# A change to a kernel

A Trainium2 kernel in raw Bass. Each change is traced through the code before it is run; then its result is given, and at the end why.

## The inputs

From the reference program:

~~~python
kernel_name = 'mk_perceiver_d2_seqx_r4_9baca3'
~~~

The reference program's inputs, by name, type and shape:

~~~text
x: float32 [1, 128, 256]
ctx_1024: float32 [1, 12544, 256]
mask_BxSxS2_bf1: bool [1, 128, 12544]
L0_xattn_Wq: float32 [256, 256]
L0_xattn_Wkv: float32 [256, 512]
L0_xattn_Wo: float32 [256, 256]
L0_attn_Wq: float32 [256, 768]
L0_attn_Wk: float32 [256, 768]
L0_attn_Wv: float32 [256, 1536]
L0_attn_Wg: float32 [256, 1536]
L0_attn_Wo: float32 [1536, 256]
L0_attn_conv_q: float32 [768, 4]
L0_attn_conv_k: float32 [768, 4]
L0_attn_conv_v: float32 [1536, 4]
L0_attn_Wgk: float32 [256, 12]
L0_attn_Wb: float32 [256, 12]
L0_attn_b_b: float32 [12]
L0_attn_A_log: float32 [12]
L0_attn_dt_bias: float32 [12]
L0_attn_g_norm_weight: float32 [128]
L0_ffn_router_w: float32 [8, 256]
L0_ffn_router_b: float32 [8]
L0_ffn_expert_w: float32 [8, 256, 256]
L0_ffn_expert_b: float32 [8, 256]
L1_xattn_Wq: float32 [256, 256]
L1_xattn_bq: float32 [256]
L1_xattn_Wk: float32 [256, 256]
L1_xattn_bk: float32 [256]
L1_xattn_Wv: float32 [256, 256]
L1_xattn_bv: float32 [256]
L1_attn_Wqkv: float32 [768, 256]
L1_attn_Wout: float32 [256, 256]
L1_attn_Wgate: float32 [256, 256]
L1_attn_bgate: float32 [256]
L1_attn_decay_param: float32 [16]
L1_ffn_Wg: float32 [256, 8]
L1_ffn_bg: float32 [8]
L1_ffn_We: float32 [8, 256, 256]
L1_ffn_be: float32 [8, 256]
~~~

## The kernel

This version passes the check below. Parts that the changes do not touch are left out, as marked.

~~~python
from contextlib import ExitStack
import concourse.bass as bass
from concourse import mybir
F32 = mybir.dt.float32
BF16 = mybir.dt.bfloat16
U8 = mybir.dt.uint8
ALU = mybir.AluOpType
ACT = mybir.ActivationFunctionType
AX = mybir.AxisListType
P = 128
D = 256
DC = D // P
M = 12544
CT = 7
CH = CT * P
# ... lines 16 to 18 left out
HCH = CH // 2
NCH = M // CH
# ... lines 21 to 26 left out
H1, D1 = 16, 16
S1 = D1 ** -0.5
# ... lines 29 to 32 left out
KROWS = NJ * D1
KONES = KROWS + 3
VW = H1 * (D1 + 1) + D1 - 1
# ... lines 36 to 39 left out
TAPS = 4
# ... lines 41 to 46 left out
def build(nc, a, out):
# ... lines 48 to 50 left out
    def S(name):
        if name not in sems:
            sems[name] = nc.alloc_semaphore(name)
        return sems[name]
    def renew(keep):
# ... lines 56 to 58 left out
        with nc.Block() as block:
            @block.gpsimd
            def _(pool):
                pool.nop()
    def some(value):
        return not (isinstance(value, int) and value <= 0)
# ... lines 65 to 69 left out
    def wcols(w, c=DC):
        return w.rearrange("(c p) n -> p c n", c=c)
    def sb(st, name, shape, dt=F32):
        return st.enter_context(nc.sbuf_tensor(name, shape, dt))
# ... lines 74 to 79 left out
    with ctx:
        psum = ctx.enter_context(nc.psum_tensor("bank", [P, 8, 512], F32))
        bank = [psum[:, i, :] for i in range(8)]
# ... lines 83 to 85 left out
        ident = sb(keep, "ident", [P, P])
# ... lines 87 to 92 left out
        half = sb(keep, "half", [P, 2])
# ... lines 94 to 112 left out
        def ln_pe(pe, tag, b):
            pe.wait_ge(S(tag + "_xn"), 1)
            for k in range(DC):
                ins = pe.transpose(bank[b][:, k * P:(k + 1) * P], xn[:, k * P:(k + 1) * P], ident[:])
            ins.then_inc(S(tag + "_xnT"), 1)
        def ln_act(act, tag, b):
            act.wait_ge(S(tag + "_xnT"), 1)
            act.copy(hT[:].rearrange("p k t -> p (k t)"), bank[b][:, 0:D]).then_inc(S(tag + "_hT"), 1)
# ... lines 121 to 132 left out
        def load_later_weights(eng, part):
            def get(dst, src):
                eng.dma_start(dst, src).then_inc(S("gw_in"), 16)
            if part == 0:
                get(Wc[:, :, 0:KB * P], wcols(a["L0_attn_Wq"]))
                get(Wc[:, :, KB * P:2 * KB * P], wcols(a["L0_attn_Wk"]))
            elif part == 1:
                get(Wc[:, :, 2 * KB * P:], wcols(a["L0_attn_Wv"]))
            elif part == 2:
                get(Wg[:], wcols(a["L0_attn_Wg"]))
            elif part == 3:
                get(Wo[:], wcols(a["L0_attn_Wo"], NH))
            elif part == 4:
                get(Wgb[:, :, 0:NH], wcols(a["L0_attn_Wgk"]))
                get(Wgb[:, :, NH:], wcols(a["L0_attn_Wb"]))
            elif part == 5:
                get(convw[:, 0:KB], wcols(a["L0_attn_conv_q"], KB))
                get(convw[:, KB:2 * KB], wcols(a["L0_attn_conv_k"], KB))
                get(convw[:, 2 * KB:], wcols(a["L0_attn_conv_v"], VB))
            elif part == 6:
                get(gbias[:, 0:NH], a["L0_attn_dt_bias"].partition_broadcast(P))
                get(gbias[:, NH:], a["L0_attn_b_b"].partition_broadcast(P))
                get(nA[:], a["L0_attn_A_log"].partition_broadcast(P))
                get(gnw[:], a["L0_attn_g_norm_weight"].partition_broadcast(P))
            elif part == 7:
                eng.dma_start(ew[:], a["L0_ffn_expert_w"].rearrange("e (c p) d -> p (e c) d", p=P)
                              ).then_inc(S("ew0_in"), 16)
        GW_LOADS = 14
        WEIGHT_PARTS = 8
        xa = ExitStack()
        Wo0 = sb(xa, "Wo0", [P, DC, D])
        run0 = sb(xa, "run0", [P, 2, H0])
        acc0 = sb(xa, "acc0", [P, H0, D0 + 1])
        o0 = sb(xa, "o0", [P, D])
        oT0 = sb(xa, "oT0", [P, DC, P])
# ... lines 168 to 179 stand in the diff
        mask0 = sb(l0, "mask0", [P, 2, CH], U8)
        pen0 = sb(l0, "pen0", [P, CH], BF16)
        gate0 = sb(l0, "gate0", [P, 2])
        sc0 = sb(l0, "sc0", [P, 2, H0, CH])
        mx0 = sb(l0, "mx0", [P, H0, 2])
        top0 = sb(l0, "top0", [P, H0])
        neg0 = sb(l0, "neg0", [P, H0])
        dm0 = sb(l0, "dm0", [P, 2, H0])
        f0 = sb(l0, "f0", [P, 2, H0])
        den0 = sb(l0, "den0", [P, 2, H0, 2])
        pT0 = sb(l0, "pT0", [P, 2, H0 * P])
        ots0 = sb(l0, "ots0", [P, H0 // 2 * P])
        v1s = sb(l0, "v1s", [P, 2, CT, VW])
        kf = sb(l0, "kf", [P, 2, HW[0]])
        kt3 = [sb(l0, f"kt3{half}", [P, 3, DC, HW[half]], BF16) for half in range(2)]
        raw1 = v0[:, 1].rearrange("p t h d -> p (t h d)")[:, 0:3 * DC * D].rearrange("p (w c d) -> p w c d", w=3, c=DC)
        kscr = [nc.dram_tensor(f"kscr{half}", (NCH, NJ, P, DC, HW[half]), BF16).ap() for half in range(2)]
# ... lines 197 to 211 stand in the diff
                pool.memset(mhalf[:], -0.5).then_inc(S("mhalf"), 1)
                pool.wait_ge(S("mhalf"), 1)
                pool.memset(ident[:], 0.0).then_inc(S("ident"), 1)
                pool.wait_ge(S("ident"), nth("ident"))
                pool.affine_select(out=ident[:], in_=ident[:], compare_op=ALU.not_equal, fill=1.0, base=0,
                                              pattern=[[-1, P]], channel_multiplier=1).then_inc(S("ident"), 1)
                pool.wait_ge(S("ident"), nth("ident"))
                ln_pool(pool, "ln0")
                pool.memset(acc0[:], 0.0).then_inc(S("acc0"), 1)
                pool.memset(run0[:], LOWEST).then_inc(S("run0_lowest"), 1)
                v = v1s[:].rearrange("p s t w -> p (s t) w")
                pool.memset(v[:, :, 0:H1 * (D1 + 1)].rearrange("p t (h d) -> p t h d", h=H1)[:, :, :, D1],
                            1.0).then_inc(S("v1_ones"), 1)
                pool.memset(v[:, :, H1 * (D1 + 1):], 0.0).then_inc(S("v1_ones"), 1)
            @block.vector
            def _(dve):
                dve.wait_ge(S("x_in"), 16)
                ln_dve(dve, "ln0")
                dve.wait_ge(S("q0_psum"), 1)
                dve.tensor_scalar(q0[:].rearrange("p b q -> p (b q)"), bank[1][:, 0:D], S0, None,
                                  ALU.mult).then_inc(S("q0"), 1)
            @block.tensor
            def _(pe):
                pe.wait_ge(S("ident"), 2)
                ln_pe(pe, "ln0", 0)
                pe.wait_ge(S("ln0_hT"), 1)
                pe.wait_ge(S("wq0_in"), 16)
                for b in range(DC):
                    for k in range(DC):
                        ins = pe.matmul(bank[1][:, b * P:(b + 1) * P], Wq0[:, k, b * P:(b + 1) * P], hT[:, k, :],
                                        start=(k == 0), stop=(k == DC - 1))
# ... lines 243 to 251 stand in the diff
        ALL0 = tuple(op for before, after in PLAN0 for op in before + after)
        PRO0 = ALL0[0:8] + ("W0",) + ALL0[8:]
        KVO = tuple(op for op in ALL0 if op[0] in "KJV")
        NKV = len(KVO)
        def kv_bank(op, s):
            return KV[(s + KVO.index(op)) % 2]
        def kv_done(op, c):
            return NKV * c + KVO.index(op) + 1
        def steps(eng, step, last):
            step(0, 0, 0)
            with eng.Fori(0, (NCH - 2) // 2) as i:
                step(i * 2 + 1, 1, i)
                step(i * 2 + 2, 0, i + 1)
            last(NCH - 1, 1, (NCH - 2) // 2)
        with nc.Block() as block:
            @block.gpsimd
            def _(pool):
                pool.tensor_copy(identb[:], ident[:]).then_inc(S("identb"), 1)
                pool.wait_ge(S("identb"), nth("identb"))
                pool.memset(onesb[:], 1.0).then_inc(S("onesb"), 1)
                pool.wait_ge(S("onesb"), nth("onesb"))
                pool.memset(tri[:], 1.0).then_inc(S("tri"), 1)
                pool.wait_ge(S("tri"), nth("tri"))
                pool.affine_select(out=tri[:], in_=tri[:], compare_op=ALU.is_ge, fill=0.0, base=0,
                                              pattern=[[1, P]], channel_multiplier=-1).then_inc(S("tri"), 1)
                pool.wait_ge(S("tri"), nth("tri"))
                pool.memset(below[:], 1.0).then_inc(S("below"), 1)
                pool.wait_ge(S("below"), nth("below"))
                pool.affine_select(out=below[:], in_=below[:], compare_op=ALU.is_gt, fill=0.0, base=0,
                                              pattern=[[-1, P]], channel_multiplier=1).then_inc(S("below"), 1)
                pool.wait_ge(S("below"), nth("below"))
                pool.memset(level[:], 0.0).then_inc(S("masks"), 1)
                pool.wait_ge(S("masks"), nth("masks"))
                for n, z in enumerate(LEVELS[:-1]):
                    v = level[:, n].rearrange("p (b u) -> p b u", u=2 * z)
                    v = v[:, :, 0:z] if n else v[:, :, z:2 * z]
                    nb = P // (2 * z)
                    first = -z if n else 0
                    pool.memset(v, 1.0 if n else -1.0).then_inc(S("masks"), 1)
                    pool.wait_ge(S("masks"), nth("masks"))
                    pool.affine_select(out=v, in_=v, compare_op=ALU.is_ge, fill=0.0, base=first,
                                                  pattern=[[-2 * z, nb], [0, z]], channel_multiplier=1).then_inc(S("masks"), 1)
                    pool.wait_ge(S("masks"), nth("masks"))
                    pool.affine_select(out=v, in_=v, compare_op=ALU.is_ge, fill=0.0, base=z - 1 - first,
                                                  pattern=[[2 * z, nb], [0, z]], channel_multiplier=-1).then_inc(S("masks"), 1)
                    pool.wait_ge(S("masks"), nth("masks"))
                pool.memset(half[:], 0.0).then_inc(S("masks"), 1)
                pool.wait_ge(S("masks"), nth("masks"))
                for e in range(2):
                    pool.memset(half[e * DK:(e + 1) * DK, e:e + 1], 1.0).then_inc(S("masks"), 1)
                    pool.wait_ge(S("masks"), nth("masks"))
                def parts(c, k):
                    half, b = k // 2, k % 2
                    kh, f = kt3[half], kf[:, k % 2, 0:HW[half]]
                    pool.wait_ge(S("kvread0"), kv_done(f"J{k}", c))
                    if b == 0:
                        if some(48 * c):
                            pool.wait_ge(S(f"kscr{half}"), 48 * c)
                    pool.tensor_copy(kh[:, 0, b], f).then_inc(S("k11"), 1)
                    pool.wait_ge(S("k11"), 4 * c + k + 1)
                    pool.tensor_tensor(kh[:, 1, b], f, kh[:, 0, b], ALU.subtract).then_inc(S("k21"), 1)
                    pool.wait_ge(S("k21"), 4 * c + k + 1)
                    pool.tensor_tensor(f, f, kh[:, 0, b], ALU.subtract).then_inc(S("kr1"), 1)
                    pool.wait_ge(S("kr1"), 4 * c + k + 1)
                    pool.tensor_tensor(kh[:, 2, b], f, kh[:, 1, b], ALU.subtract).then_inc(S("k31"), 1)
                for c in range(NCH):
                    for k in range(4):
                        parts(c, k)
            @block.sync
# ... lines 321 to 328 stand in the diff
                def store_keys(c, half):
                    sp.wait_ge(S("k31"), 4 * c + 2 * half + 2)
                    for j, n in K_RUNS:
                        sp.dma_start(kscr[half][c, j:j + n].rearrange("k p b m -> p k (b m)"),
                                     kt3[half][:, 0:n].rearrange("p k b m -> p k (b m)")).then_inc(S(f"kscr{half}"), 16)
                def store_values(c):
                    sp.wait_ge(S("kvread0"), kv_done("V6", c))
# ... lines 336 to 350 stand in the diff
                    store_keys(c, 0)
                    store_values(c)
                    store_keys(c, 1)
                    if c + 2 < NCH:
                        load(c + 2, c % 2)
                    if c < WEIGHT_PARTS:
                        load_later_weights(sp, c)
                for half in range(2):
                    sp.wait_ge(S(f"kscr{half}"), 48 * NCH)
                    sp.wait_ge(S(f"vscr_{half}"), 16 * NCH // 2)
            @block.tensor
            def _(pe):
                def kv_free(op, c):
                    i = KVO.index(op)
                    if some(NKV * c + i - 1):
# ... lines 366 to 387 stand in the diff
                            ins = pe.matmul(bank[kv_bank(op, s)][:, 0:HCH], Wk0[:, i, b * P:(b + 1) * P],
# ... lines 389 to 405 stand in the diff
                                            ctxT0[:, i, HO[half]:HO[half] + HW[half]], start=(i == 0), stop=(i == DC - 1))
                        ins.then_inc(S("kv0"), 1)
                    elif op[0] == "S":
                        if isinstance(c, int) and c == 0:
# ... lines 410 to 418 stand in the diff
                                  kT0[r, h // 2, half * HCH:(half + 1) * HCH],
# ... lines 420 to 426 stand in the diff
                                            Wv01[:, i].rearrange("p w o -> p (w o)"),
                                            start=(i == 0), stop=(i == DC - 1))
                        ins.then_inc(S("kv0"), 1)
                def turn_exps(c, s, t):
                    pe.wait_ge(S("exp0"), 8 * c + (4 if (t + 1) * P <= HCH else 8))
                    if some(CT * c + t - 1):
                        pe.wait_ge(S("pT0"), CT * c + t - 1)
                    for h in range(H0):
                        ins = pe.transpose(bank[PT[(s + t) % 2]][:, h * P:(h + 1) * P],
                                           sc0[:, s, h, t * P:(t + 1) * P], ident[:])
                    ins.then_inc(S("pt0"), 1)
                def values(c, s, t):
                    pe.wait_ge(S("pT0"), CT * c + t + 1)
                    if t == 0:
                        if some(c):
                            pe.wait_ge(S("ots0"), c)
                    pe.wait_ge(S("kvread0"), kv_done(f"V{t}", c))
                    for h in range(H0):
                        ins = pe.matmul(bank[OT][h % 2 * D0:(h % 2 + 1) * D0, h // 2 * P:(h // 2 + 1) * P],
                                        v0[:, s, t, h, :], pT0[:, (s + t) % 2, h * P:(h + 1) * P],
                                        start=(t == 0 and h < 2), stop=(t == CT - 1), skip_group_check=True)
                    ins.then_inc(S("pv0"), 1)
                def turn(c):
                    pe.wait_ge(S("ots0"), c + 1)
                    pe.wait_ge(S("acc0"), 4 * c + 1)
                    for j in range(H0 // 2):
                        ins = pe.transpose(bank[OB][:, j * P:(j + 1) * P], ots0[:, j * P:(j + 1) * P], ident[:])
                    ins.then_inc(S("ob0"), 1)
                for op in PRO0:
                    side(op, 0, 0, 0)
                def step(c, s, n, ahead=True):
                    turn_exps(c, s, 0)
                    if not (isinstance(c, int) and c == 0):
                        turn(c - 1)
                    for t in range(CT):
                        if t + 1 < CT:
                            turn_exps(c, s, t + 1)
                        for op in PLAN0[t][0] if ahead else ():
                            side(op, c + 1, 1 - s, n + s)
                        values(c, s, t)
                        for op in PLAN0[t][1] if ahead else ():
                            side(op, c + 1, 1 - s, n + s)
                steps(pe, step, lambda c, s, n: step(c, s, n, False))
                turn(NCH - 1)
            @block.vector
            def _(dve):
# ... lines 473 to 484 stand in the diff
                        if k == 0:
                            dve.wait_ge(S("pen0"), c + 1)
                            if some(CT * (c - 1)):
                                dve.wait_ge(S("pt0"), CT * (c - 1))
                        dve.memset(gate0[:, k % 2:k % 2 + 1], 0.0)
                        dve.tensor_tensor_reduce(out=sc0[:, s, h, half * HCH:(half + 1) * HCH],
                                                 in0=bank[SX[k % 2]][:, 0:HCH],
# ... lines 492 to 497 stand in the diff
                            dve.wait_ge(S("exp0"), 8 * c)
                        dve.tensor_scalar(neg0[:], run0[:, s], -1.0, None, ALU.mult).then_inc(S("neg0"), 1)
                        if some(c - 1):
                            dve.wait_ge(S("f0"), c - 1)
                        dve.tensor_tensor(dm0[:, s], run0[:, 1 - s], run0[:, s], ALU.subtract).then_inc(S("dm0"), 1)
                def read_out(c):
                    dve.wait_ge(S("pv0"), CT * (c + 1))
                    dve.wait_ge(S("acc0"), 4 * c + 1)
                    dve.tensor_copy(ots0[:], bank[OT][:, 0:H0 // 2 * P]).then_inc(S("ots0"), 1)
                def rescale(c, s):
                    dve.wait_ge(S("acc0"), 4 * c + 1)
                    dve.wait_ge(S("f0"), c + 1)
                    dve.tensor_tensor(acc0[:], acc0[:], bc(f0[:, s, :], 2, [P, H0, D0 + 1]), ALU.mult).then_inc(S("acc0"), 1)
                    for half in range(2):
                        dve.wait_ge(S("acc0"), 4 * c + 2 + half)
                        dve.tensor_tensor(acc0[:, :, D0], acc0[:, :, D0], den0[:, s, :, half],
                                          ALU.add).then_inc(S("acc0"), 1)
                    dve.wait_ge(S("ob0"), c + 1)
                    dve.tensor_tensor(acc0[:, :, 0:D0], acc0[:, :, 0:D0],
                                      bank[OB][:, 0:D].rearrange("p (h d) -> p h d", h=H0),
                                      ALU.add).then_inc(S("acc0"), 1)
                def penalty(c, s, n):
                    dve.wait_ge(S(f"mask0_{s}"), 16 * n + 16)
                    if some(8 * c):
                        dve.wait_ge(S("smread0"), 8 * c)
                    dve.tensor_scalar(pen0[:], mask0[:, s], MASKED, -MASKED, ALU.mult,
                                      ALU.add).then_inc(S("pen0"), 1)
                penalty(0, 0, 0)
                for op in PRO0:
                    side(op, 0, 0, 0)
                def step(c, s, n):
                    if not (isinstance(c, int) and c == 0):
                        read_out(c - 1)
                    for op in ALL0:
                        side(op, c + 1, 1 - s, n + s)
                        if op == "T1":
                            penalty(c + 1, 1 - s, n + s)
                        if op == "T2" and not (isinstance(c, int) and c == 0):
                            rescale(c - 1, 1 - s)
                def last(c, s, n):
                    read_out(c - 1)
                    rescale(c - 1, 1 - s)
                    read_out(c)
                    rescale(c, s)
                steps(dve, step, last)
            @block.scalar
            def _(act):
                def side(op, c, s, n):
                    k = int(op[1:])
                    if op[0] == "K":
                        half, b = k // 2, k % 2
                        act.wait_ge(S("kv0"), kv_done(op, c))
                        if some(8 * c):
                            act.wait_ge(S("sm0"), 8 * c)
                        act.copy(kT0[:, b, half * HCH:(half + 1) * HCH],
# ... lines 553 to 563 stand in the diff
                        act.wait_ge(S("kv0"), kv_done(op, c))
                        if isinstance(c, int) and c == 0 and k == 0:
                            act.wait_ge(S("b1_in"), 48)
                        if some(4 * c + k - 1):
                            act.wait_ge(S("k31"), 4 * c + k - 1)
                        act.activation(kf[:, k % 2, 0:HW[half]], bank[kv_bank(op, s)][:, 0:HW[half]], ACT.Identity,
                                       bias=b1[:, 1, b:b + 1]).then_inc(S("kvread0"), 1)
                    elif op[0] == "V":
                        act.wait_ge(S("kv0"), kv_done(op, c))
                        if some(CT * (c - 1)):
                            act.wait_ge(S("pv0"), CT * (c - 1))
                        if k == 0:
                            if isinstance(c, int) and c == 0:
                                act.wait_ge(S("v1_ones"), 2)
                            if some(16 * n):
                                act.wait_ge(S(f"vscr_{s}"), 16 * n)
                        act.copy(v0[:, s, k], bank[kv_bank(op, s)][:, 0:D].rearrange("p (h d) -> p h d", h=H0))
                        act.copy(v1s[:, s, k, 0:H1 * (D1 + 1)].rearrange("p (h d) -> p h d", h=H1)[:, :, 0:D1],
                                 bank[kv_bank(op, s)][:, D:2 * D].rearrange("p (h d) -> p h d", h=H1)
                                 ).then_inc(S("kvread0"), 1)
                    elif op[0] == "E":
                        exps(c, s, 0, k)
                    elif op[0] == "F":
                        act.wait_ge(S("dm0"), c + 1)
                        act.activation(f0[:, s, :], dm0[:, s, :], ACT.Exp).then_inc(S("f0"), 1)
                def exps(c, s, half, h):
                    cols = slice(half * HCH, (half + 1) * HCH)
                    act.wait_ge(S("neg0"), c + 1)
                    act.activation(sc0[:, s, h, cols], sc0[:, s, h, cols], ACT.Exp, bias=neg0[:, h:h + 1],
                                   accum_out=den0[:, s, h, half:half + 1]).then_inc(S("exp0"), 1)
                def take_exps(c, s, t):
                    act.wait_ge(S("pt0"), CT * c + t + 1)
                    if some(CT * c + t - 1):
                        act.wait_ge(S("pv0"), CT * c + t - 1)
                    u = (s + t) % 2
                    act.copy(pT0[:, u, :], bank[PT[u]][:]).then_inc(S("pT0"), 1)
                for op in PRO0:
                    side(op, 0, 0, 0)
                def step(c, s, n, ahead=True):
                    take_exps(c, s, 0)
                    for t in range(CT):
                        if t + 1 < CT:
# ... lines 606 to 612 left out
        l0.close()
# ... lines 614 to 649 left out
        def hb(g):
            return slice(g * GH, (g + 1) * GH)
# ... lines 652 to 657 left out
        with nc.Block() as block:
            @block.gpsimd
            def _(pool):
# ... lines 661 to 691 left out
            def _(dve):
# ... lines 693 to 751 left out
                for g in range(NG):
# ... lines 753 to 758 left out
                    dve.tensor_tensor(U[:, hb(g)], U[:, hb(g)], bc(ident[:], 1, [P, GH, P]), ALU.add).then_inc(S("U1"), 1)
# ... lines 760 to 799 left out
                    dve.tensor_tensor(oh[:, hb(g)], oh[:, hb(g)], bc(ss[:, hb(g)], 2, [P, GH, DV]), ALU.mult).then_inc(S("on"), 1)
# ... lines 801 to 813 left out
            def _(act):
                def tap(g):
                    b0, n = GROUPS[g]
                    act.wait_ge(S("cproj"), g + 1)
                    act.copy(xpad[:, b0:b0 + n, TAPS - 1:], b4(GBANK[g])[:, 0:n])
# ... lines 819 to 822 left out
                def keep_rows(g):
                    b0, n = GROUPS[g]
                    act.wait_ge(S("cproj"), g + 1)
                    act.copy(xpad[:, b0:b0 + n, TAPS - 1:], b4(GBANK[g])[:, 0:n]).then_inc(S("qcopy"), 1)
                def products(g, part):
# ... lines 828 to 832 left out
                    for j in range(2 * part, 2 * part + 2):
                        for k in range(TAPS):
                            late, w_ = TAPS - 1 - k, convw[:, b0 + j, k:k + 1]
                            if g < 4:
                                ins = act.activation(vp[:, k, g % 2, j], xpad[:, b0 + j, k:k + P], ACT.Copy, scale=w_)
                            else:
                                ins = act.activation(vp[:, k, g % 2, j, late:], bank[GBANK[g]][:, j * P:(j + 1) * P - late],
                                                     ACT.Copy, scale=w_)
# ... lines 841 to 848 left out
                def first_inverse(g):
                    act.wait_ge(S("X1_psum"), g + 1)
                    act.copy(X[:, hb(g)], b4(ZB[g])).then_inc(S("X1"), 1)
                act.wait_ge(S("o0T_psum"), 1)
                act.copy(oT0[:].rearrange("p k t -> p (k t)"), bank[7][:, 0:D]).then_inc(S("o0T"), 1)
# ... lines 854 to 887 left out
                for n in range(1, NL):
                    for g in range(NG):
                        act.wait_ge(S("XT"), NG * (n - 1) + g + 1)
                        act.copy(U[:, hb(g)], b4(XB[g])).then_inc(S("U"), 1)
# ... lines 892 to 907 left out
                for g in range(NG):
                    act.wait_ge(S("wmm"), g + 1)
                    act.copy(w[:, hb(g)], b4(XB[g])).then_inc(S("w"), 1)
                for g in range(NG):
                    act.wait_ge(S("zmm"), g + 1)
                    act.copy(Z[HALF:, hb(g)], b4(ZB[g])[HALF:]).then_inc(S("z"), 1)
# ... lines 914 to 916 left out
                for g in range(NG):
                    act.wait_ge(S("oT_psum"), g + 1)
                    act.copy(oT[:, hb(g)], b4(ZB[g])).then_inc(S("oT"), 1)
            @block.tensor
            def _(pe):
                def heads(g, b, lhs, rhs, name, transpose=False):
                    for j in range(GH):
                        h = g * GH + j
                        o = bank[b][:, j * P:(j + 1) * P]
                        ins = pe.transpose(o, lhs(h), ident[:]) if transpose else \
# ... lines 927 to 961 left out
                for k in range(DC):
                    ins = pe.transpose(bank[7][:, k * P:(k + 1) * P], o0[:, k * P:(k + 1) * P], ident[:])
# ... lines 964 to 1076 left out
        def experts(tag, router, router_rows, router_bias, expert_bias, top, last, loads=None, clears=None, turned=None):
# ... lines 1078 to 1102 left out
            with nc.Block() as block:
                @block.sync
                def _(sp):
                    if router_rows:
                        sp.dma_start(rw[:], router).then_inc(S(n("rw_in")), 16)
                    else:
                        sp.dma_start(rwT[:], wcols(router)).then_inc(S(n("rw_in")), 16)
# ... lines 1110 to 1118 left out
                def _(pool):
# ... lines 1120 to 1125 left out
                def _(pe):
                    def expert(i):
                        if i >= 2:
                            pe.wait_ge(S(n("eT")), i - 1)
                        for k in range(DC):
                            for c in range(DC):
                                ins = pe.transpose(bank[3 + i % 2][:, (k * DC + c) * P:(k * DC + c + 1) * P],
                                                   ew[:, i * DC + c, k * P:(k + 1) * P], ident[:])
# ... lines 1134 to 1140 left out
                    if router_rows:
                        for k in range(DC):
                            ins = pe.transpose(bank[1][:, k * E:(k + 1) * E], rw[:, k * P:(k + 1) * P], ident[0:E, 0:E])
# ... lines 1144 to 1159 left out
                    pe.transpose(bank[1][0:E, 0:P], wt[:], ident[:]).then_inc(S(n("wtT_psum")), 1)
# ... lines 1161 to 1164 left out
                def _(act):
                    def expert(i):
                        act.wait_ge(S(n("eT_psum")), i + 1)
                        act.copy(eT[:, :, i, :], bank[3 + i % 2][:].rearrange("p (k o) -> p k o", k=DC)
# ... lines 1169 to 1172 left out
                    if router_rows:
                        act.wait_ge(S(n("rwT_psum")), 1)
                        act.copy(rwT[:].rearrange("p k e -> p (k e)"), bank[1][:, 0:DC * E]).then_inc(S(n("rwT")), 1)
# ... lines 1176 to 1183 left out
                    act.copy(wtT[:], bank[1][0:E, 0:P]).then_inc(S(n("wtT")), 1)
                @block.vector
                def _(dve):
# ... lines 1187 to 1242 left out
        acc1 = sb(xb, "acc1", [P, H1, D1 + 1])
# ... lines 1244 to 1250 left out
        v1 = sb(l1, "v1", [P, R1, CT, VW])
# ... lines 1252 to 1264 left out
        def gather(sp, c, half):
            sp.dma_start(krows[half][0:KROWS, c % R1].rearrange("r h m -> r (h m)"),
                         kscr[half][c].rearrange("j (d h) b m -> (j d) (h b m)", d=D1)
                         ).then_inc(S(f"krows{half}_{c % R1}"), 16)
# ... lines 1269 to 1271 left out
        def l1_loads(sp):
            o = (0, 6, 8, 10)
            for k, name in enumerate(("L1_attn_Wqkv", "L1_attn_Wout", "L1_attn_Wgate")):
                sp.dma_start(lraw[:, o[k]:o[k + 1]], wcols(a[name], o[k + 1] - o[k])).then_inc(S("lraw_in"), 16)
# ... lines 1276 to 1297 left out
        UNITS = CT * H1 // GH
# ... lines 1299 to 1308 left out
        def plan1(c, t, k):
            for op in PLAN1[t][k]:
# ... lines 1311 to 1313 left out
                elif op == "M":
# ... lines 1315 to 1322 left out
        SMSEQ = PRO1 + tuple(op for c in range(NCH) for t in range(CT) for k in range(SLOTS) for op in plan1(c, t, k)) + (("R", NCH - 1, 0),)
# ... lines 1324 to 1326 left out
        def krow(h):
            return h % (P // D1) * DC + h // (P // D1)
        with nc.Block() as block:
            @block.sync
            def _(sp):
                def rows(c):
# ... lines 1333 to 1343 left out
                for j in range(NJ):
                    sp.dma_start(qrows[j * D1:(j + 1) * D1, 0],
                                 qscr[Q_TERM[j]].rearrange("(h d) q -> d h q", d=D1)).then_inc(S("qrows_in"), 16)
# ... lines 1347 to 1352 left out
                rows(0)
                gather(sp, 2, 1)
                fetch_values(sp, 2)
                for c in range(NCH):
# ... lines 1357 to 1361 left out
                    if c + 1 < NCH:
                        rows(c + 1)
# ... lines 1364 to 1369 left out
            def _(pool):
                def maximum(c):
# ... lines 1372 to 1374 left out
                    if some(c):
                        pool.wait_ge(S("mt1"), c)
                    pool.tensor_scalar(n31[:, 0, 0:H1], run1[:, s], -1.0, None, ALU.mult).then_inc(S("maxstep1"), 1)
                    if some(c - 1):
# ... lines 1379 to 1386 left out
                def rescale(c):
                    pool.wait_ge(S("acc1"), 2 * c + 1)
                    pool.wait_ge(S("f1"), c + 1)
                    pool.tensor_tensor(acc1[:], acc1[:], bc(f1[:, c % 2, :], 2, [P, H1, D1 + 1]), ALU.mult).then_inc(S("acc1"), 1)
# ... lines 1391 to 1405 left out
            def _(pe):
                def sm_free(op):
                    i = SMPOS[op] - 2
                    if i >= 0:
# ... lines 1410 to 1412 left out
                        elif kind == "M":
# ... lines 1414 to 1416 left out
                def score(c, h):
                    r, b = c % R1, sm_bank(("S", c, h))
                    if h == 0:
                        for half in range(2):
                            pe.wait_ge(S(f"krows{half}_{r}"), 16 * (c // R1 + 1))
# ... lines 1422 to 1431 left out
                def turn(c):
# ... lines 1433 to 1435 left out
                    for j in range(4):
                        ins = pe.transpose(bank[b][:, j * P:(j + 1) * P], ots1[:, j * P:(j + 1) * P], ident[:])
                    ins.then_inc(S("ob1"), 1)
                def side(kind, c, h):
                    if kind == "S":
                        score(c, h)
                    elif kind == "M":
# ... lines 1443 to 1445 left out
                def scores(c, u):
# ... lines 1447 to 1453 left out
                    if some(g - 2):
                        pe.wait_ge(S("exp1"), g - 2)
                    half = t // HT[0]
                    cols = slice((t - half * HT[0]) * P, (t - half * HT[0] + 1) * P)
# ... lines 1458 to 1462 left out
                def values(c, u):
                    t, j, g = u // 4, u % 4, UNITS * c + u
                    pe.wait_ge(S("exp1"), g + 1)
                    if u == 0:
                        if some(c):
                            pe.wait_ge(S("ots1"), c)
                        pe.wait_ge(S(f"v1_{c % R1}"), 16 * (c // R1 + 1))
                    for i in range(GH):
                        h = GH * j + i
                        ins = pe.matmul(bank[OT1][32 * i:32 * i + 32, j * P:(j + 1) * P],
                                        v1[:, c % R1, t, h * (D1 + 1):h * (D1 + 1) + 32],
                                        p1[:, g % PR, i * P:(i + 1) * P],
                                        start=(u == 0), stop=(t == CT - 1), skip_group_check=True)
# ... lines 1476 to 1484 left out
                for i, b in enumerate(LB):
                    for k in range(DC):
                        for c in range(2):
                            ins = pe.transpose(bank[b][:, (k * 2 + c) * P:(k * 2 + c + 1) * P],
                                               lraw[:, 2 * i + c, k * P:(k + 1) * P], ident[:])
# ... lines 1490 to 1496 left out
                for c in range(NCH):
                    for t in range(CT):
                        for k in range(SLOTS):
                            if k < 2:
                                for u in (4 * t + 2 * k + 4, 4 * t + 2 * k + 5):
                                    if u < UNITS:
                                        scores(c, u)
                                    elif c + 1 < NCH:
# ... lines 1505 to 1512 left out
            def _(dve):
# ... lines 1514 to 1527 left out
                def largest(c, h):
                    b = sm_bank(("S", c, h))
                    dve.wait_ge(S("sm1"), H1 * c + h + 1)
                    dve.tensor_reduce(mx1[:, c % 2, h:h + 1],
                                      psum[:, b:b + 2, :].rearrange("p b n -> p (b n)")[:, 0:CH],
                                      AX.X, ALU.max).then_inc(S("smread1"), 1)
                def read_out(c):
                    dve.wait_ge(S("pv1"), UNITS * (c + 1))
                    if some(c):
                        dve.wait_ge(S("ob1"), c)
                    dve.tensor_copy(ots1[:], bank[OT1][:]).then_inc(S("ots1"), 1)
                def running(c):
                    s = c % 2
                    dve.wait_ge(S("smread1"), H1 * (c + 1))
                    if some(c):
                        dve.wait_ge(S("dm1"), c)
                    dve.tensor_tensor(run1[:, s], run1[:, 1 - s], mx1[:, s], ALU.max).then_inc(S("run1"), 1)
                def add_values(c):
                    dve.wait_ge(S("acc1"), 2 * c + 2)
                    dve.wait_ge(S("ob1"), c + 1)
                    dve.tensor_tensor(acc1[:], acc1[:],
                                      bank[sm_bank(("R", c, 0))].rearrange("p (h d) -> p h d", h=H1)[:, :, 0:D1 + 1],
                                      ALU.add).then_inc(S("acc1"), 1)
                def side(kind, c, h):
# ... lines 1552 to 1555 left out
                    elif kind == "R":
# ... lines 1557 to 1570 left out
                for c in range(NCH):
                    if some(c):
                        read_out(c - 1)
                    for t in range(CT):
# ... lines 1575 to 1580 left out
            def _(act):
                def rows_of_maximum(c):
                    act.wait_ge(S("mt1"), c + 1)
                    act.copy(n3T1[:, c % 2, :], bankb[sm_bank(("M", c, 0))][0:3 * HP, 0:P]).then_inc(S("n3T1"), 1)
                    act.wait_ge(S("dm1"), c + 1)
                    act.activation(f1[:, c % 2, :], dm1[:, c % 2, :], ACT.Exp).then_inc(S("f1"), 1)
                def softmax(c, u):
                    g = UNITS * c + u
                    act.wait_ge(S("st1"), g + 1)
                    if some(g - PR + 1):
# ... lines 1591 to 1593 left out
                for i, b in enumerate(LB):
                    act.wait_ge(S("lT_psum"), i + 1)
                    act.copy(lT[:, :, 2 * i:2 * i + 2, :], bank[b][:].rearrange("p (k c o) -> p k c o", k=DC, c=2)
# ... lines 1597 to 1602 left out
                for c in range(NCH):
                    for t in range(CT):
                        for k in range(SLOTS):
                            if k < 2:
                                for u in (4 * t + 2 * k + 4, 4 * t + 2 * k + 5):
                                    if u < UNITS:
                                        softmax(c, u)
                                    elif c + 1 < NCH:
# ... lines 1611 to 1627 left out
        with nc.Block() as block:
            @block.gpsimd
            def _(pool):
                ln_pool(pool, "ln3")
            @block.vector
            def _(dve):
                dve.reciprocal(rd1[:], acc1[:, :, D1]).then_inc(S("lstep"), 1)
                dve.wait_ge(S("lstep"), nth("lstep"))
                o3 = o1[:].rearrange("p (h d) -> p h d", h=H1)
                dve.tensor_tensor(o3, acc1[:, :, 0:D1], bc(rd1[:], 2, [P, H1, D1]), ALU.mult).then_inc(S("lstep"), 1)
# ... lines 1638 to 1644 left out
                dve.wait_ge(S("eng"), 1)
# ... lines 1646 to 1678 left out
            def _(act):
                def expert(i):
                    act.wait_ge(S("moe1eT_psum"), i + 1)
                    act.copy(eT1[:, :, i, :], bank[EB[i % 4]][:].rearrange("p (k o) -> p k o", k=DC)).then_inc(S("moe1eT"), 1)
                ln_act(act, "ln3", 0)
                act.wait_ge(S("ng"), 1)
                act.activation(ng[:], ng[:], ACT.Exp).then_inc(S("eng"), 1)
                act.wait_ge(S("qkv_psum"), 2)
                act.copy(qkv[:, 4:6], bank[4][:, 0:D].rearrange("p (c t) -> p c t", c=2)).then_inc(S("vl"), 1)
# ... lines 1688 to 1698 left out
            def _(pe):
                def expert(i):
                    if i >= 4:
                        pe.wait_ge(S("moe1eT"), i - 3)
                    for k in range(DC):
                        for c in range(DC):
                            ins = pe.transpose(bank[EB[i % 4]][:, (k * DC + c) * P:(k * DC + c + 1) * P],
                                               ew[:, i * DC + c, k * P:(k + 1) * P], ident[:])
# ... lines 1707 to 1759 left out
~~~

## The check

Each version is built for the chip and then run in the instruction-level simulator with its race detector on. The run must end, and the outputs must be finite and agree with the reference within bounds. A version can fail by a data race, a semaphore race, a deadlock, NaN or inf, wrong values, a read of memory that it has not written, or a refusal by the build. The simulator fills memory that was never written with NaN and refuses most reads of bytes that still belong to an earlier tile.

## Change 1, to the kernel above

~~~diff
--- before.py
+++ after.py
@@ -168,12 +168,15 @@
         rd0 = sb(xa, "rd0", [P, H0])
         fl0 = sb(xa, "fl0", [P, H0])
         l0 = ExitStack()
+        SQ = 32
+        QC = D * SQ // P
+        HG = HCH // SQ
         Wq0 = sb(l0, "Wq0", [P, DC, D])
         Wk0 = sb(l0, "Wk0", [P, DC, D])
         WTk = sb(l0, "WTk", [P, DC, D])
         Wv01 = sb(l0, "Wv01", [P, DC, 2, D])
         q0 = sb(l0, "q0", [P, DC, P])
-        ctx0 = sb(l0, "ctx0", [P, 2, CT, D])
+        ctx0 = sb(l0, "ctx0", [P, 2, CH // SQ, QC])
         ctxT0 = sb(l0, "ctxT0", [P, DC, CH])
         kT0 = sb(l0, "kT0", [P, DC, CH])
         v0 = sb(l0, "v0", [P, 2, CT, H0, D0])
@@ -197,15 +200,26 @@
         vscr = nc.dram_tensor("vscr", (NCH, P, CT, VW), F32).ap()
         ctx_rows = a["ctx_1024"].rearrange("b m d -> (b m) d")
         mask_rows = a["mask_BxSxS2_bf1"].rearrange("b q m -> (b q) m")
-        def chunk_of(c):
-            return ctx_rows[bass.ds(c * CH, CH), :].rearrange("(t p) d -> p t d", p=P)
+        def load_quarters(eng, tile, m, name):
+            rows = m.rearrange("(i t) d -> t i d", t=SQ)
+            for j in range(P // SQ):
+                eng.dma_start(tile[j * SQ:(j + 1) * SQ], rows[:, :, j * QC:(j + 1) * QC]).then_inc(S(name), 16)
+        def load_context(eng, c, s):
+            for half in range(2):
+                load_quarters(eng, ctx0[:, s, half * HG:(half + 1) * HG], ctx_rows[bass.ds(c * CH + half * HCH, HCH), :],
+                              f"ctx0_{s}_{half}")
+        def input_rows(m):
+            return m.rearrange("(j k c) o -> j c k o", k=DC, c=SQ)
+        def load_permuted(sp, tile, m, name):
+            rows = input_rows(m)
+            for j in range(P // SQ):
+                sp.dma_start(tile[j * SQ:(j + 1) * SQ], rows[j]).then_inc(S(name), 16)
         with nc.Block() as block:
             @block.sync
             def _(sp):
                 sp.dma_start(xres[:], a["x"].rearrange("b q d -> (b q) d")).then_inc(S("x_in"), 16)
                 sp.dma_start(Wq0[:], wcols(a["L0_xattn_Wq"])).then_inc(S("wq0_in"), 16)
-                sp.dma_start(ctx0[:, 0], chunk_of(0)).then_inc(S("ctx0_0"), 16)
-                sp.dma_start(Wk0[:], wcols(a["L0_xattn_Wkv"][:, 0:D])).then_inc(S("wk0_in"), 16)
+                load_permuted(sp, Wk0[:], a["L0_xattn_Wkv"][:, 0:D], "wk0_in")
                 sp.dma_start(mask0[:, 0], mask_rows[:, 0:CH]).then_inc(S("mask0_0"), 16)
             @block.gpsimd
             def _(pool):
@@ -243,9 +257,9 @@
                 ins.then_inc(S("q0_psum"), 1)
             @block.scalar
             def _(act):
+                load_context(act, 0, 0)
                 ln_act(act, "ln0", 0)
         SX, KV, PT, OT, OB = (0, 3), (1, 2), (4, 5), 6, 7
-        TG = ((0, 0, 4), (1, 0, 4), (0, 4, 3), (1, 4, 3))
         PLAN0 = ((("T0", "T1"), ("T2", "T3")), (("K0", "K1"), ("K2", "K3")), (("S0", "S1"), ("J0", "S2", "S3")),
                  (("V0", "S4", "S5"), ("J1", "S6", "S7", "M0")), (("V1", "E0", "E1", "E2", "E3"), ("V2", "V3")),
                  (("J2",), ("V4", "V5")), (("V6", "F0"), ("J3",)))
@@ -321,8 +335,8 @@
             def _(sp):
                 def load(c, s):
                     if some(4 * (c - 1)):
-                        sp.wait_ge(S("xp0"), 4 * (c - 1))
-                    sp.dma_start(ctx0[:, s], chunk_of(c)).then_inc(S(f"ctx0_{s}"), 16)
+                        sp.wait_ge(S("ctxT0"), 4 * (c - 1))
+                    load_context(sp, c, s)
                     if some(c - 1):
                         sp.wait_ge(S("pen0"), c - 1)
                     sp.dma_start(mask0[:, s], mask_rows[:, bass.ds(c * CH, CH)]).then_inc(S(f"mask0_{s}"), 16)
@@ -336,15 +350,18 @@
                     sp.dma_start(vscr[c].rearrange("p t w -> p (t w)"),
                                  v1s[:, c % 2].rearrange("p t w -> p (t w)")).then_inc(S(f"vscr_{c % 2}"), 16)
                 for k, name in ((1, "L1_xattn_Wk"), (2, "L1_xattn_Wv"), (0, "L1_xattn_Wq")):
-                    sp.dma_start(raw1[:, k], wcols(a[name])).then_inc(S("raw1_in"), 16)
-                sp.dma_start(Wv01[:, :, 0, :], wcols(a["L0_xattn_Wkv"][:, D:2 * D])).then_inc(S("wv0_in"), 16)
+                    if k:
+                        load_quarters(sp, raw1[:, k].rearrange("p c (i d) -> p (c i) d", d=QC), a[name], "raw1_in")
+                    else:
+                        sp.dma_start(raw1[:, k], wcols(a[name])).then_inc(S("raw1_in"), 16)
+                load_permuted(sp, Wv01[:, :, 0, :], a["L0_xattn_Wkv"][:, D:2 * D], "wv0_in")
                 for b in range(DC):
                     sp.dma_start(b1[:, 1, b:b + 1],
                                  a["L1_xattn_bk"][b * P:(b + 1) * P].rearrange("(h d one) -> d h one", d=D1, one=1),
                                  allow_slow_non_contiguous=True).then_inc(S("b1_in"), 16)
                 sp.dma_start(b1[:, 0, :], a["L1_xattn_bq"].rearrange("(c p) -> p c", c=DC),
                              allow_slow_non_contiguous=True).then_inc(S("b1_in"), 16)
-                sp.dma_start(ctx0[:, 1], chunk_of(1)).then_inc(S("ctx0_1"), 16)
+                load_context(sp, 1, 1)
                 sp.dma_start(mask0[:, 1], mask_rows[:, CH:2 * CH]).then_inc(S("mask0_1"), 16)
                 sp.dma_start(Wo0[:], wcols(a["L0_xattn_Wo"])).then_inc(S("wo0_in"), 16)
                 for c in range(NCH):
@@ -366,22 +383,10 @@
                         pe.wait_ge(S("kvread0"), NKV * c + i - 1)
                 def side(op, c, s, n):
                     k = int(op[1:])
-                    if op[0] == "T":
-                        if k == 0:
-                            pe.wait_ge(S(f"ctx0_{s}"), 16 * n + 16)
-                            if some(8 * c):
-                                pe.wait_ge(S("smread0"), 8 * c)
-                        if k >= 2:
-                            pe.wait_ge(S("ctxT0"), 4 * c + k - 1)
-                        h, t0, nt = TG[k]
-                        for t in range(nt):
-                            ins = pe.transpose(bank[SX[k % 2]][:, t * P:(t + 1) * P], ctx0[:, s, t0 + t, h * P:(h + 1) * P],
-                                               ident[:])
-                        ins.then_inc(S("xp0"), 1)
-                    elif op[0] == "K":
+                    if op[0] == "K":
                         half, b = k // 2, k % 2
                         if isinstance(c, int) and c == 0:
-                            pe.wait_ge(S("wk0_in"), 16)
+                            pe.wait_ge(S("wk0_in"), 64)
                         pe.wait_ge(S("ctxT0"), 4 * c + 2 * half + 2)
                         kv_free(op, c)
                         for i in range(DC):
@@ -389,17 +394,16 @@
                                             ctxT0[:, i, half * HCH:(half + 1) * HCH], start=(i == 0), stop=(i == DC - 1))
                         ins.then_inc(S("kv0"), 1)
                     elif op[0] == "W":
-                        pe.wait_ge(S("raw1_in"), 48)
-                        for w_, b in ((1, OT), (2, OB), (0, PT[0])):
-                            for i in range(DC):
-                                for o in range(DC):
-                                    ins = pe.transpose(bank[b][:, (i * DC + o) * P:(i * DC + o + 1) * P],
-                                                       raw1[:, w_, o, i * P:(i + 1) * P], ident[:])
-                            ins.then_inc(S("WT1_psum"), 1)
+                        pe.wait_ge(S("raw1_in"), 144)
+                        for i in range(DC):
+                            for o in range(DC):
+                                ins = pe.transpose(bank[PT[0]][:, (i * DC + o) * P:(i * DC + o + 1) * P],
+                                                   raw1[:, 0, o, i * P:(i + 1) * P], ident[:])
+                        ins.then_inc(S("WT1_psum"), 1)
                     elif op[0] == "J":
                         half, b = k // 2, k % 2
                         if isinstance(c, int) and c == 0 and k == 0:
-                            pe.wait_ge(S("WT1"), 3)
+                            pe.wait_ge(S("WT1"), 3 * DC + 1)
                         kv_free(op, c)
                         for i in range(DC):
                             ins = pe.matmul(bank[kv_bank(op, s)][:, 0:HW[half]], WTk[:, i, b * P:(b + 1) * P],
@@ -410,9 +414,7 @@
                             pe.wait_ge(S("q0"), 1)
                         half, h = k // H0, k % H0
                         pe.wait_ge(S("kvread0"), kv_done(f"K{2 * half + h // 2}", c))
-                        if k == 0:
-                            pe.wait_ge(S("ctxT0"), 4 * c + 4)
-                        if k >= 2:
+                        if some(8 * c + k - 1):
                             pe.wait_ge(S("smread0"), 8 * c + k - 1)
                         r = slice(h % 2 * D0, (h % 2 + 1) * D0)
                         pe.matmul(bank[SX[k % 2]][:, 0:HCH], q0[r, h // 2, :],
@@ -420,7 +422,7 @@
                                   start=True, stop=True).then_inc(S("sm0"), 1)
                     elif op[0] == "V":
                         if isinstance(c, int) and c == 0 and k == 0:
-                            pe.wait_ge(S("wv0_in"), 16)
+                            pe.wait_ge(S("wv0_in"), 64)
                         kv_free(op, c)
                         for i in range(DC):
                             ins = pe.matmul(bank[kv_bank(op, s)][:], ctxT0[:, i, k * P:(k + 1) * P],
@@ -473,12 +475,14 @@
                 def side(op, c, s, n):
                     k = int(op[1:])
                     if op[0] == "T":
-                        h, t0, nt = TG[k]
-                        dve.wait_ge(S("xp0"), 4 * c + k + 1)
-                        if some(NKV * c):
+                        half, i = k // 2, k % 2
+                        if i == 0:
+                            dve.wait_ge(S(f"ctx0_{s}_{half}"), 64 * n + 64)
+                        if k == 0 and some(NKV * c):
                             dve.wait_ge(S("kv0"), NKV * c)
-                        dve.tensor_copy(ctxT0[:, h, t0 * P:(t0 + nt) * P],
-                                        bank[SX[k % 2]][:, 0:nt * P]).then_inc(S("ctxT0"), 1)
+                        groups = slice(half * HG, (half + 1) * HG)
+                        dve.transpose(ctxT0[:, i, half * HCH:(half + 1) * HCH],
+                                      ctx0[:, s, groups, i * SQ:(i + 1) * SQ]).then_inc(S("ctxT0"), 1)
                     elif op[0] == "S":
                         half, h = k // H0, k % H0
                         dve.wait_ge(S("sm0"), 8 * c + k + 1)
@@ -492,6 +496,15 @@
                                                  in1=pen0[:, half * HCH:(half + 1) * HCH], scale=1.0,
                                                  scalar=LOWEST, op0=ALU.add, op1=ALU.max,
                                                  accum_out=mx0[:, h, half:half + 1]).then_inc(S("smread0"), 1)
+                    elif op[0] == "W":
+                        dve.wait_ge(S("raw1_in"), 144)
+                        quarters = raw1.rearrange("p w c (i d) -> p w (c i) d", d=QC)
+                        for i in range(DC):
+                            for b in range(DC):
+                                dve.transpose(WTk[:, i, b * P:(b + 1) * P].rearrange("p (d h) -> p h d", d=D1),
+                                              quarters[:, 1, b * (P // SQ):(b + 1) * (P // SQ), i * SQ:(i + 1) * SQ]
+                                              ).then_inc(S("WT1"), 1)
+                            dve.transpose(Wv01[:, i, 1, :], quarters[:, 2, :, i * SQ:(i + 1) * SQ]).then_inc(S("WT1"), 1)
                     elif op[0] == "M":
                         running_maximum(dve, "0", c, s, mx0, top0, run0, 8, 2)
                         if some(8 * c):
@@ -553,11 +566,6 @@
                                  bank[kv_bank(op, s)][:, 0:HCH]).then_inc(S("kvread0"), 1)
                     elif op[0] == "W":
                         act.wait_ge(S("WT1_psum"), 1)
-                        act.copy(WTk[:].rearrange("p k (b d h) -> p (k b) h d", b=DC, d=D1),
-                                 bank[OT].rearrange("p (kb h d) -> p kb h d", kb=DC * DC, d=D1)).then_inc(S("WT1"), 1)
-                        act.wait_ge(S("WT1_psum"), 2)
-                        act.copy(Wv01[:, :, 1, :], bank[OB].rearrange("p (k o) -> p k o", k=DC)).then_inc(S("WT1"), 1)
-                        act.wait_ge(S("WT1_psum"), 3)
                         act.copy(WTq[:].rearrange("p k o -> p (k o)"), bank[PT[0]]).then_inc(S("WT1"), 1)
                     elif op[0] == "J":
                         half, b = k // 2, k % 2
~~~

### Trace

**Step 1. The hunks in order.**
1. Allocation: SQ = 32, QC = 256·32/128 = 64 and HG = 448/32 = 14. `ctx0` becomes `[P, 2, 28, 64]`.
2. First block: new helpers. The SP engine loads `Wk0` permuted (`wk0_in`). The context semaphores become `ctx0_{s}_{half}`.
3. ScalarE now issues `load_context(act, 0, 0)`, and `TG` is gone.
4. `load` waits on `ctxT0` instead of `xp0`.
5. `raw1` slots 1 and 2 are loaded in quarters, slot 0 as before. `Wv01` half 0 is permuted. Chunk 1 uses `load_context`.
6. PE loses its T branch. The K wait becomes 64. W only transposes slot 0 into bank 4. J waits `WT1` 7.
7. PE S: the `ctxT0` wait goes, and the `smread0` wait covers every k. The V wait becomes 64.
8. VectorE T transposes SBUF to SBUF into `ctxT0`.
9. VectorE gains a W branch that writes `WTk` and `Wv01[:, i, 1, :]`.
10. ScalarE W keeps only the `WTq` copy.

**Step 2. Does the context layout match?** `rows = m.rearrange("(i t) d -> t i d", t=SQ)` and a slice `j*QC:(j+1)*QC` put m[32g+t, 64j+e] at partition 32j+t, group g, column e. Both sides of the DMA are [32, 14, 64]. The size is 2·28·64 = 3584 floats, equal to the old 2·7·256. The transpose reads columns 32i to 32i+31 of each group. The Trainium skill's VectorE page says the engine's transpose works on independent 32×32 blocks, so out[32j+c, 32g+t] = m[32g+t, 64j+32i+c]. Thus `ctxT0[32j+c, i, row]` holds feature 64j+32i+c. Row order along the free dimension stays natural, so the V slices `k * P:(k + 1) * P` and the score columns keep their meaning.

**Step 3. Do the weights share that feature order?** `"(j k c) o -> j c k o", k=DC, c=SQ` gives partition 32j+c, slot k, holding row 64j+32k+c. `Wk0` and `Wv01[:, :, 0, :]` therefore contract the same features as `ctxT0`. The slices are [32, 2, 256] on both sides. Four DMAs give 64, matching both PE waits.

For the layer 1 weights, the quarter load has i = 8 and puts W[32g+t, 64j+e] at partition 32j+t, group g. The transpose for (i, b) yields at partition 32j+c, stream position n, the value W[128b+n, 64j+32i+c]. The old code put n = 16h+d at column 8d+h. The new output view, `"p (d h) -> p h d", d=D1`, walks [8, 16] with steps 1 and 8, so n lands at 8d+h as well. `Wv01[:, i, 1, :]` receives n = 0..255 in order, which is the old layout with permuted inputs. `WTq` still comes from `wcols` and PE, unpermuted, as its contraction is not over the context.

**Step 4. Is the transpose operand legal?** Input is fp32 [128, 14, 32] and output [128, 448]; for `WTk` they are [128, 4, 32] and [128, 8, 16]. Element counts agree at 448, 128 and 256, all multiples of 32, and all operands are SBUF over 128 partitions. The skill gives 32×32 blocks, SBUF to SBUF. It does not say whether the free dimensions of the two views must have equal shapes. Nothing printed refuses them, but this stays an open risk, mainly for the 8×16 output.

**Step 5. `raw1` and `WT1` counts.** `raw1_in` gets 4·16 + 4·16 + 16 = 144, as both waiters ask. `WT1` gets per i two from `WTk` and one from `Wv01`, so 6, plus 1 from ScalarE, which is 7 = 3·DC+1. Seven is reached only with everything done. PE's order is K3, W0, S0, S1, J0, …, V0, so V0 is behind J0's wait. VectorE runs `side` over `PRO0`, so it does meet W0. The loads are issued by SP with nothing before them that needs W0.

`raw1` aliases `v0[:, 1]`. ScalarE first overwrites it for chunk 1's V0, behind `kv0` ≥ `kv_done("V0", 1)`. That PE matmul follows J0's wait on seven, so all VectorE reads have ended. PE's own read ended before `WT1_psum`. Bank 4's next writer, `turn_exps`, also follows that wait. Banks 6 and 7 lose a writer and its reader together.

**Step 6. Context semaphores through the loop.** Chunk 0: n = 0, wait 64, four DMAs per half from ScalarE. The memory is written before the read. Step 0 prepares chunk 1 with s = 1, n = 0: 64. In the loop with i = 2, `step(5, 1, 2)` prepares chunk 6, slot 0, n = 3: wait 256, and chunks 0, 2, 4, 6 have posted 4·64. The last prepared chunk is 13, n = 6: 448. These agree.

Could a later DMA fill an earlier wait? `load(c)` waits `ctxT0` ≥ 4(c-1), so every T of chunk c-2 has completed, and T0 and T2 had waited for both halves. That closes the semaphore race and the overwrite of `ctx0` alike. For `load(2)` the value is 4; for `load(13)` it is 48, chunks 0 to 11. T1 and T3 follow T0 and T2 on the same in-order queue and read the same halves.

**Step 7. Can T overwrite `ctxT0` too early or K read it too early?** NKV = 4+4+7 = 15. T0 waits `kv0` ≥ 15c, all readers of chunk c-1; T1 to T3 are issued behind that wait. K0 waits `4 * c + 2 * half + 2`: 4c+2 means T0 and T1, columns 0 to 447 for both i. K2 waits 4c+4. J0 may read past column 448, but K2 and K3 stand before it in `PLAN0`, so all four transposes are complete.

**Step 8. Score banks after the T removal.** S0 of chunk c writes bank 0, last read as score 6 of chunk c-1, counted 8c-1. The wait is 8c+0-1. S1 on bank 3 waits 8c, the read of score 7. For c = 1 these are 7 and 8. For c = 0, values -1 and 0 are skipped; bank 0's earlier use by `ln0` belongs to the previous block. The removed `ctxT0` wait only protected T's use of these banks, which is gone. `kT0` overwrite is held by ScalarE's `sm0` wait of 8c, untouched.

**Step 9. Cycles and leftovers.** T of chunk c+1 on VectorE needs PE's chunk c matmuls, already issued ahead in PE's order. SP's `load(c + 2)` needs `ctxT0` 4(c+1), produced before step c. No cycle forms. No printed wait still names `xp0` or `ctx0_{s}`. The semaphore count grows by one. New transposes have one input each, so the different-quadrant hang in the skill's VectorE page does not apply. `SQ`, `QC` and `HG` could collide with left-out names; the printed lines show none.

**Step 10. Weighing.** No printed line yields a race, a cycle or a wrong value. The riskiest new access is the strided `WTk` write with its 8×16 view. Its order is right by step 3, and its readers are closed by `pe.wait_ge(S("WT1"), 3 * DC + 1)`. The remaining doubt is a builder rule on transpose shapes. The forecast is that the version passes.

Verdict before the run: it passes the check (chance of passing: 82 in 100).

### Result

The version passed the check. It also gave the right result on a Trainium2 chip.

## Why change 1 passed

A near version failed with a semaphore race:

~~~text
SemaphoreRace: DVE (I-1838) waits for semaphore $117 ctx0_0 >= 64, which can be met by Activation (I-104) (incremented it to 16), Activation (I-105) (incremented it to 32), Activation (I-106) (incremented it to 48), Activation (I-107) (incremented it to 64) and also by Activation (I-108) (incremented it to 80), Activation (I-109) (incremented it to 96), Activation (I-110) (incremented it to 112), Activation (I-111) (incremented it to 128): on hardware the wait may pass after either.
~~~

From that version to this one:

~~~diff
--- before.py
+++ after.py
@@ -207,5 +207,6 @@
         def load_context(eng, c, s):
             for half in range(2):
-                load_quarters(eng, ctx0[:, s, half * HG:(half + 1) * HG], ctx_rows[bass.ds(c * CH + half * HCH, HCH), :], f"ctx0_{s}")
+                load_quarters(eng, ctx0[:, s, half * HG:(half + 1) * HG], ctx_rows[bass.ds(c * CH + half * HCH, HCH), :],
+                              f"ctx0_{s}_{half}")
         def input_rows(m):
             return m.rearrange("(j k c) o -> j c k o", k=DC, c=SQ)
@@ -476,5 +477,6 @@
                     if op[0] == "T":
                         half, i = k // 2, k % 2
-                        dve.wait_ge(S(f"ctx0_{s}"), 128 * n + 64 * half + 64)
+                        if i == 0:
+                            dve.wait_ge(S(f"ctx0_{s}_{half}"), 64 * n + 64)
                         if k == 0 and some(NKV * c):
                             dve.wait_ge(S("kv0"), NKV * c)
~~~

The easiest place to break is the context load. `load_context` starts eight DMAs for one chunk, four per half, with nothing between them, and T0 reads only the first half.

The near version put all eight on `ctx0_{s}`. Its T0 waited for `128 * n + 64 * half + 64`, which is 64 for chunk 0. The message names DVE I-1838 with that wait, and says that either Activation I-104 to I-107 or I-108 to I-111 can meet it. An arrival count of 64 does not say which half landed.

Here the name is `f"ctx0_{s}_{half}"`, and the wait is `64 * n + 64`. For n = 0, only the four DMAs of that half can raise that semaphore, and all four must finish. Reuse is held by `sp.wait_ge(S("ctxT0"), 4 * (c - 1))`: no load of chunk c starts before all transposes of chunk c-2 are done, so earlier waits have passed.

The rule is the Trainium skill's DMA page: DMAs complete in no fixed order, and two in flight on one semaphore can satisfy a partial count early. The message applies the same rule. The near version's message comes from the checker; its effect on a chip is not run.

The trace in hindsight. Step 6 decided it, with "four DMAs per half" against a wait of 64 and the `ctxT0` wait before reuse. It asked only about a later chunk's DMAs; it did not ask what one shared semaphore for both halves would do, and step 10 named the `WTk` write as riskiest instead. The pass settles the doubts of step 4 about transpose operand shapes and of step 9 about `SQ`, `QC` and `HG` colliding with left-out names. On the chip the result was right too, so the 32×32 layout of steps 2 and 3 holds.

To carry over. When a change splits one load into several DMAs and waits for only some of them, check that every DMA able to raise the semaphore before that wait passes is one the wait needs, or is ordered after the increments the wait counts; otherwise each separately awaited part needs its own semaphore or such an order.
